# Gated windowed cross-attention, then a gated quantised SiLU feed-forward

A Trainium2 kernel in raw Bass, and a series of changes to it. Each change is traced through the code, then its result is given.

The kernel runs 16 batches of four attention stages, then NC feed-forward passes of 96 units, with one hand-written instruction stream per engine and semaphores as the only order between them. In each stage TensorE writes scores, probability sums and a few projections into PSUM; VectorE softens the scores and takes low halves, ScalarE takes exponentials and high halves, and GpSimd splits probabilities and computes the inverse deviations. Except for the last ones, projections rotate over the three banks of `proj`, and `emptied_proj` and `turned_back` tell TensorE when a bank has been read. The page "PSUM — Partial Sum Buffer" of the Trainium skill says that two engines may not access one bank in the same 32-partition quadrant at once, whatever columns they touch, so waits keep such accesses apart. In the feed-forward, SyncE loads integer weight pieces into two raw slots, GpSimd and ScalarE prepare them, and each down product is added into `oacc` either by VectorE or by ScalarE and GpSimd through `d_part`.

## The inputs

The reference program's inputs, by name, type and shape:

~~~text
x: float32 [16, 128, 1024]
ctx_4096: float32 [16, 128, 1024]
g_xattn: float32 [1]
g_ffn: float32 [1]
L0_xattn_Wq: float32 [128, 128]
L0_xattn_bq: float32 [128]
L0_xattn_Wk: float32 [128, 128]
L0_xattn_bk: float32 [128]
L0_xattn_Wv: float32 [128, 128]
L0_xattn_bv: float32 [128]
L0_xattn_Wo: float32 [128, 128]
L0_xattn_bo: float32 [128]
L0_ffn_gate_w: int32 [1024, 3584]
L0_ffn_gate_z: int32 [8, 3584]
L0_ffn_gate_s: float32 [8, 3584]
L0_ffn_up_w: int32 [1024, 3584]
L0_ffn_up_z: int32 [8, 3584]
L0_ffn_up_s: float32 [8, 3584]
L0_ffn_down_w: int32 [3584, 1024]
L0_ffn_down_z: int32 [28, 1024]
L0_ffn_down_s: float32 [28, 1024]
~~~

## The kernel

This version passes the check below. Parts that the changes do not touch are left out, as marked.

~~~python
import concourse.bass as bass
from concourse import mybir
from contextlib import ExitStack
def flamingo_layer(nc, x_in, ctx_in, g_xattn, g_ffn, WqT, bq, WkT, bk, WvT, bv, WoT, bo,
                   gate_w, gate_z, gate_s, up_w, up_z, up_s, down_w, down_z, down_s, out):
    fp32, fp16, bf16, i32 = mybir.dt.float32, mybir.dt.float16, mybir.dt.bfloat16, mybir.dt.int32
    ALU, ACT, AX = mybir.AluOpType, mybir.ActivationFunctionType, mybir.AxisListType
    P = 128
    B, C, T = x_in.shape
    HEADS, WIN = 8, 16
    HD = C // HEADS
    PAD = WIN // 2
    QB = 32
    KW = QB + WIN
    NJ = T // QB
    HG = 4
    GC = HG * HD
    S = 4
    JQ = NJ // S
    JJ = P // QB
    JG = JQ // JJ
    HALF = 512
    EPS = 1e-5
    MASKED = -1e30
    VW = P // QB
    NV = T // P
    F = gate_w.shape[1]
    NK = T // P
    SC = 2
    NC = F // (P * SC)
    ROWS = B * C
    TB = 1024
    NT = ROWS // TB
    TT = TB // P
    NQT = NT * SC
    QU = 3 * NK
    NU = NQT * QU
    QG = 2 * NK
    QS = QG - 2
    NCT = T // P
    LAG = NK + 3
    D_DVE = (2, 7)
    XS = 256.0
    KH = NK // 2
    NGU = 4 * SC
    ND = 2 * SC
    NPC = NGU + ND
    ctx = ExitStack()
    with ctx:
        def sb(name, shape, dt, stack=ctx):
            return stack.enter_context(nc.sbuf_tensor(name, shape, dt))
        def sem(name):
            return ctx.enter_context(nc.semaphore(name))
        xT = sb("xT", [P, B, 2, NK, P], fp16)
        ident = sb("ident", [P, P], fp32)
        gates = sb("gates", [P, 2], fp32)
        tanh_g = sb("tanh_g", [P, 2], fp32)
        scales = sb("scales", [P, F // P, 3, NK], fp32)
        scale = sb("scale", [P, 2, SC, 3, NK], fp32)
        def as_rows(b, n=1):
            return xT[:, b:b + n].rearrange("p b h k r -> p (b h k r)").bitcast(fp32)
        gu_stage, d_stage = as_rows(B - 4, 4), as_rows(B - 5)
        att = ExitStack()
        ct = sb("ct", [P, T], fp32, att)
        k_hl = sb("k_hl", [P, 2, T], fp16, att)
        vn_hl = sb("vn_hl", [P, NV, HEADS, 2, HD], fp16, att)
        rows = [sb("row0", [P, T], fp32, att)]
        q_hl = [sb("q_hl0", [P, 2, T], fp16, att)]
        km = [sb("km0", [P, 2, HG, T + WIN], fp16, att)]
        vt = [sb("vt0", [P, NJ, HEADS, 2, HD], fp16, att)]
        q_hl.append(sb("q_hl1", [P, 2, T], fp16, att))
        km.append(sb("km1", [P, 2, HG, T + WIN], fp16, att))
        vt.append(sb("vt1", [P, NJ, HEADS, 2, HD], fp16, att))
        rows.append(sb("row1", [P, T], fp32, att))
        p_hl = sb("p_hl", [P, 2, 2 * JQ * 2 * KW + P - 2 * KW], fp16, att)
        pT = sb("pT", [P, 2, 2, JQ * P], fp16, att)
# ... lines 77 to 106 left out
        V_MOVES = 16 * 2 * (VW + 2)
# ... lines 108 to 112 left out
        def sums_at(n):
            at = JQ * KW + JG * HEADS * (n % 2)
            return bank[4][:, 0:JG * HEADS] if n == S * B - 1 else score[0][:, at:at + JG * HEADS]
        att.close()
        raw_w = sb("raw_w", [P, 2, KH, P], i32)
        raw_z = sb("raw_z", [P, 2, KH, P], i32)
        w_int = sb("w_int", [P, 2, SC, 2, NK, P], fp16)
        d_int = sb("d_int", [P, 2, SC, T], fp16)
        acc = sb("acc", [P, 2, 2, TB], fp32)
        h_hi = sb("h_hi", [P, 2, TB], fp16)
        h_lo = sb("h_lo", [P, 2, TB], fp16)
        d_part = sb("d_part", [P, 2, TB], fp32)
        oacc = sb("oacc", [P, NCT, NT, TB], fp32)
        row_dram = nc.dram_tensor("rows_after_attention", (B, P, T), fp32, kind="Internal").ap()
        pair = [ctx.enter_context(nc.psum_tensor(f"bank{n}", [P, 2, HALF], fp32)) for n in range(4)]
        bank = [pair[n // 2][:, n % 2, :] for n in range(8)]
        proj, score, mixed = (bank[0], bank[1], bank[7]), bank[2:4], bank[6]
        turned = [half[:, :].bitcast(fp16) for half in bank[4:6]]
        all_scores = pair[1][:, :, 0:JQ * KW].rearrange("p n (j k) -> p n j k", k=KW)
        all_mixed = mixed[:, 0:JG * HEADS * 2 * HD].rearrange("p (x a d) -> p x a d", a=2, d=HD)
        wv_loaded, wk_loaded, wq_loaded, wo_loaded = (
            sem("wv_loaded"), sem("wk_loaded"), sem("wq_loaded"), sem("wo_loaded"))
        bias_loaded, bv_loaded, gates_loaded = sem("bias_loaded"), sem("bv_loaded"), sem("gates_loaded")
# ... lines 136 to 164 left out
        stored, oacc_zeroed = sem("stored"), sem("oacc_zeroed")
        def tasks_of(b, s):
            v, k, q = ([(kind, b + 1, n) for n in range(2)] if b + 1 < B else [] for kind in "vkq")
            t, o = ([(kind, b - 1, n) for n in range(2)] if b else [] for kind in "to")
            x = [("x", b - 2, 0)] if b >= 2 else []
            x_end = [("x", b - 3, 1)] if b >= 3 else []
            return ((x_end, k[:1], k[1:]), (q[:1], q[1:], t[:1]), (v[:1], v[1:], t[1:]), (x, o[:1], o[1:]))[s]
# ... lines 172 to 190 left out
        LAST_MIX, LAST_T, LAST_X, LAST_O, LAST_TURN = 2, 5, 8, 11, 20
        NEXT_NORM, LAST_ADD, LAST_STD, LAST_NORM, LAST_XT = 4, 12, 13, 16, 21
# ... lines 193 to 200 left out
        ZERO_SUMS_AT, EARLY_TILES = (1, 4, 7, 12, 25, 29, 31, 34), 6
        N_ZERO, N_CAST = 4, 3
# ... lines 203 to 205 left out
        def down_unit(c, u):
            x = u // 3 - LAG
            return None if isinstance(c, int) and NQT * NK * c + x < 0 else x
        def count(c, x, mine):
            own = [r for r in range(NK) if ((r + LAG) % NK in D_DVE) == mine]
            return c * NQT * len(own) + x // NK * len(own) + sum(r <= x % NK for r in own)
        def by_dve(x):
            return (x + LAG) % NK in D_DVE
        def down_emptied(c, x):
            return (d_summed if by_dve(x) else d_scaled), count(c, x, by_dve(x))
        def emptied(c, u):
            before = u - 4
            while True:
# ... lines 219 to 224 left out
                if m < 2:
                    return summed, (cc * NQT + q) * QS + 2 * k + m - 1
                if down_unit(cc, v) is not None:
                    return down_emptied(cc, down_unit(cc, v))
                before -= 4
        def due(c, u, late, last):
            j, at = (u - late) // 8, (u - late) % 8
            if u < late or at or j >= NPC:
                return []
            if j < ND:
                return [(c, NGU + j)]
            return [] if last else [(c + 1, j - ND)]
        left = [("down", x) for x in range(NQT * NK - LAG, NQT * NK)]
        end = []
        for n in range(max(len(left), TT)):
            end += left[n:n + 1] + ([("out", n)] if n < TT else [])
        end += [("out", b) for b in range(TT, B)]
        def end_emptied(n):
            if n < 4:
                return emptied(NC - 1, NU + n)
            kind, x = end[n - 4]
            return (out_ready, x + 1) if kind == "out" else down_emptied(NC - 1, x)
        def passes(one):
            for c in range(NC):
                one(c, c % 2, c == 0, c == NC - 1)
        block = ctx.enter_context(nc.Block())
        @block.sync
        def _(sp):
            def load_x(b):
                if b >= 4:
                    sp.wait_ge(row_kept, 16 * (b - 3))
# ... lines 256 to 303 left out
            for m, v in enumerate((gate_s, up_s)):
                sp.dma_start(gu_stage[m * NK:(m + 1) * NK, 0:F], v).then_inc(s_loaded, 16)
            sp.dma_start(d_stage[0:F // P, :], down_s).then_inc(s_loaded, 16)
            move_k(0)
            load_ctx(1)
            place_v(0)
            place_pads()
            def load_piece(c, n, first=False):
                slot = n % 2
                if not first:
# ... lines 314 to 351 left out
            def one(c, par, first, last):
                for n in range(NGU, NPC):
                    load_piece(c, n)
                    if first and n == NGU + 1:
                        keep_row(B - 1)
                if not last:
                    for n in range(NGU):
                        load_piece(c + 1, n)
            passes(one)
            for b in range(B):
                if b % TT == 0:
                    sp.wait_ge(unit_ready, (NC * NQT - (NT - 1 - b // TT) * SC) * QG)
                sp.dma_start(as_rows(b), row_dram[b]).then_inc(row_back[b // TT], 16)
            for b in range(B):
                sp.wait_ge(out_ready, b + 1)
                sp.dma_start(out[b], as_rows(b)).then_inc(stored, 16)
            sp.wait_ge(stored, 16 * B)
        @block.gpsimd
        def _(pool):
            nc.gpsimd.memset(minus_half[:, :], -0.5).then_inc(consts_made, 1)
            nc.gpsimd.memset(ident[:, :], 0.0).then_inc(consts_made, 1)
            nc.gpsimd.memset(spread[:, :], 0.0).then_inc(consts_made, 1)
            nc.gpsimd.memset(window[:, :], 0.0).then_inc(consts_made, 1)
            nc.gpsimd.memset(ones16[:, :], 1.0).then_inc(zeroed, 1)
            for buf in range(2):
                nc.gpsimd.memset(p_hl[:, buf, 2 * JQ * 2 * KW:], 0.0).then_inc(zeroed, 1)
            def inverse_std(b, which, moments_ready, used, made):
                pool.wait_ge(moments_ready, b + 1)
                if b:
                    pool.wait_ge(used, b)
                one = slice(which, which + 1)
                nc.gpsimd.tensor_scalar(var_eps[:, one], mv[:, which, 1:2], EPS, None, ALU.add)\
                    .then_inc(eps_added[which], 1)
                pool.wait_ge(eps_added[which], b + 1)
                nc.gpsimd.tensor_tensor(rstd[:, one], var_eps[:, one], minus_half[:, :], ALU.pow)\
                    .then_inc(root_taken[which], 1)
                pool.wait_ge(root_taken[which], b + 1)
                nc.gpsimd.tensor_scalar(shift[:, one], mv[:, which, 0:1], rstd[:, one], -1.0, ALU.mult, ALU.mult)\
                    .then_inc(made, 1)
            def set_residual(b):
# ... lines 392 to 394 left out
                nc.gpsimd.tensor_scalar(rows[b % 4][:, :], rows[b % 4][:, :], bo_g[:, 0:1], None, ALU.add)\
                    .then_inc(residual_set, 1)
            def split_p(b, s):
                n, buf = S * b + s, (S * b + s) % 2
                pool.wait_ge(probs_ready, n + 1)
                if n >= 2:
                    pool.wait_ge(probs_turned, n - 1)
                src = pr[:, buf].rearrange("p g x k -> p (g x) k")
                hi, lo = halves_of_p(buf)
                nc.gpsimd.tensor_copy(hi, src).then_inc(p_hi, 1)
                pool.wait_ge(p_hi, n + 1)
                nc.gpsimd.tensor_tensor(lo, src, hi, ALU.subtract).then_inc(p_lo, 1)
# ... lines 407 to 440 left out
                .then_inc(km_zeroed[1], 1)
            for b in range(B):
                for s in range(S):
                    if S * b + s >= 3:
                        normalize(S * b + s - 3)
                    if s == 1 and b >= 2:
                        inverse_std(b - 2, 1, mv2_done, row_normed, shift2_done)
                    if s == 2:
                        set_residual(b)
                    if b == B - 1 and s < N_ZERO:
                        take_zero(0, s)
                    split_p(b, s)
                    if s == 3 and b + 2 < B:
                        inverse_std(b + 2, 0, mv_done, x_normed, shift_done)
            normalize(S * B - 3)
            normalize(S * B - 2)
            inverse_std(B - 2, 1, mv2_done, row_normed, shift2_done)
            normalize(S * B - 1)
            def low_hidden(c, q):
                c, q = (c - 1, NQT - 1) if q < 0 else (c, q)
                pool.wait_ge(h_hi_ready, c * NQT + q + 1)
                nc.gpsimd.tensor_tensor(h_lo[:, q % 2, :], acc[:, q % 2, 0, :], h_hi[:, q % 2, :], ALU.subtract)\
                    .then_inc(h_lo_ready, 1)
            def add_down(c, x):
                n = count(c, x, False)
                pool.wait_ge(d_scaled, n)
                if not isinstance(n, int) or n > 1:
                    pool.wait_ge(d_added, n - 1)
                else:
                    pool.wait_ge(oacc_zeroed, NCT)
                part = d_part[:, (count(0, x, False) - 1) % 2, :]
                into = oacc[:, x % NCT, x // NCT // SC % NT, :]
                nc.gpsimd.tensor_tensor(into, into, part, ALU.add).then_inc(d_added, 1)
            for n in range(N_ZERO, NGU):
                take_zero(0, n)
            def zero_sums(tile):
# ... lines 477 to 480 left out
                if tile == EARLY_TILES:
                    pool.wait_ge(row_kept, 16 * B)
                    pool.wait_ge(emptied_proj, len(low_place))
                nc.gpsimd.memset(oacc[:, tile], 0.0).then_inc(oacc_zeroed, 1)
            def one(c, par, first, last):
                for u in range(NU):
                    for at in due(c, u, 0, last):
                        take_zero(*at)
                    if first and u in ZERO_SUMS_AT:
                        zero_sums(ZERO_SUMS_AT.index(u))
                    if first and u == LAST_STD:
                        inverse_std(B - 1, 1, mv2_done, row_normed, shift2_done)
                    if u % QU == 4 and not (first and u == 4):
                        low_hidden(c, u // QU - 1)
                    x = down_unit(c, u)
                    if u % 3 == 2 and x is not None and not by_dve(x):
                        add_down(c, x)
# ... lines 498 to 503 left out
        def _(act):
            def take_high(kind, b, n):
                if kind == "o":
                    return
                act.wait_ge(projected, done(kind, b, n))
                src = bank_of(kind, b, n)
                if kind == "t":
                    nc.scalar.activation(oT[:, n * HALF:(n + 1) * HALF], src, ACT.Copy).then_inc(turned_back, 1)
                elif kind == "v":
                    if n == 0 and b:
                        act.wait_ge(v_placed, V_MOVES * b)
                    nc.scalar.activation(vn_hl[:, 4 * n:4 * n + 4, :, 0, :],
                                         src.rearrange("p (n h d) -> p n h d", h=HEADS, d=HD), ACT.Copy)\
                        .then_inc(high_taken, 1)
                elif kind == "k":
                    if n == 0 and b:
                        act.wait_ge(k_moved, 128 * b)
                    nc.scalar.activation(k_hl[:, 0, n * HALF:(n + 1) * HALF], src, ACT.Identity, bias=bias[:, 1:2])\
                        .then_inc(high_taken, 1)
                elif kind == "q":
                    nc.scalar.activation(q_hl[b % 2][:, 0, n * HALF:(n + 1) * HALF], src, ACT.Identity, bias=bias[:, 0:1])\
                        .then_inc(high_taken, 1)
                elif kind == "x":
                    nc.scalar.activation(xT[:, b, 0, 4 * n:4 * n + 4, :].rearrange("p k r -> p (k r)"), src,
                                         ACT.Copy, scale=XS).then_inc(high_taken, 1)
            def exp(n):
                act.wait_ge(shifted, n + 1)
                nc.scalar.activation(pr[:, n % 2], pr[:, n % 2], ACT.Exp, scale=HD ** -0.5).then_inc(probs_ready, 1)
            def take_pT(n):
# ... lines 533 to 535 left out
                last.then_inc(pT_ready, 1)
            def norm_x(b):
                act.wait_ge(shift_done, b + 1)
                if b:
                    act.wait_ge(projected, done("o", b - 3, 1) if b >= 3 else done("q", b - 1, 1))
                nc.scalar.activation(xn[:, :], rows[b % 4][:, :], ACT.Identity, bias=shift[:, 0:1], scale=rstd[:, 0:1])\
                    .then_inc(x_normed, 1)
            def norm_row(b):
                act.wait_ge(shift2_done, b + 1)
                if b:
                    act.wait_ge(projected, done("x", b - 1, 1))
                else:
                    act.wait_ge(pad_placed, 128)
                nc.scalar.activation(xr[:, :], rows[b % 4][:, :], ACT.Identity, bias=shift[:, 1:2], scale=rstd[:, 1:2])\
                    .then_inc(row_normed, 1)
            def cast_piece(c, n, par):
                act.wait_ge(zero_taken, c * NPC + n + 1)
                if n < NGU:
                    if not isinstance(c, int) or c >= 2:
                        act.wait_ge(unit_ready, (c - 1) * NQT * QG)
                    k = n // 2 % 2 * KH
                    dst = w_int[:, par, n // 4, n % 2, k:k + KH, :].rearrange("p k i -> p (k i)")
                else:
                    if not isinstance(c, int) or c >= 2:
                        act.wait_ge(down_ready, (c - 1) * NQT * NCT + 1)
                    col = n % 2 * HALF
                    dst = d_int[:, par, (n - NGU) // 2, col:col + HALF]
                nc.scalar.activation(dst, raw_z[:, n % 2].rearrange("p k i -> p (k i)"), ACT.Copy).then_inc(w_cast, 1)
# ... lines 564 to 586 left out
            nc.scalar.activation(scales[:, :, 0:2, :].rearrange("p n m k -> p n (m k)"),
                                 bank[5][:, 0:F // P * 2 * NK].rearrange("p (n mk) -> p n mk", mk=2 * NK),
                                 ACT.Copy).then_inc(s_kept, 1)
            nc.scalar.activation(scales[:, :, 2, :].rearrange("p n t -> p t n"),
                                 bank[4][:, 0:NCT * (F // P)].rearrange("p (t n) -> p t n", t=NCT),
                                 ACT.Copy).then_inc(s_kept, 1)
            for b in range(B):
                for s in range(S):
                    n = S * b + s
                    if s == 0 and b + 1 < B:
                        norm_x(b + 1)
                    first, second, third = tasks_of(b, s)
                    for t in first:
                        take_high(*t)
                    exp(n)
                    for t in second + third:
                        take_high(*t)
                    if n:
                        take_pT(n - 1)
                    if s == 1 and b >= 2:
                        norm_row(b - 2)
                    if b == B - 1 and 1 <= s <= N_CAST:
                        cast_piece(0, s - 1, 0)
            take_pT(S * B - 1)
            for t in end_tasks:
                take_high(*t)
            def take_scales(c, par):
                if not isinstance(c, int) or c >= 2:
                    act.wait_ge(summed, (c - 1) * NQT * QS)
                    act.wait_ge(d_summed, count(c - 1, -1, True))
                nc.scalar.activation(scale[:, par], scales[:, bass.ds(c * SC, SC)], ACT.Copy).then_inc(scale_ready, 1)
            def start(c, u, par):
                q, t, i, k, m = quarter(u)
                act.wait_ge(unit_ready, (c * NQT + q) * QG + m + 1)
                if u == 0:
                    act.wait_ge(scale_ready, c + 1)
                if m == 0 and (not isinstance(c, int) or c > 0 or q >= 2):
                    act.wait_ge(h_lo_ready, c * NQT + q - 1)
                nc.scalar.activation(acc[:, q % 2, m, :], pair[u % 4][:, :, :].rearrange("p h r -> p (h r)"),
                                     ACT.Copy, scale=scale[:, par, i, m, 0:1]).then_inc(acc_started, 1)
            def silu(c, q):
                act.wait_ge(summed, (c * NQT + q + 1) * QS - 1)
                nc.scalar.activation(acc[:, q % 2, 0, :], acc[:, q % 2, 0, :], ACT.Silu, scale=1.0 / XS)\
                    .then_inc(silu_ready, 1)
            def high_hidden(c, q):
                c, q = (c - 1, NQT - 1) if q < 0 else (c, q)
                act.wait_ge(hid_ready, c * NQT + q + 1)
                if not isinstance(c, int) or c > 0 or q >= 2:
                    act.wait_ge(down_ready, (c * NQT + q - 1) * NCT)
                nc.scalar.activation(h_hi[:, q % 2, :], acc[:, q % 2, 0, :], ACT.Copy).then_inc(h_hi_ready, 1)
            def scale_down(c, x, par, slot):
                n = count(c, x, False)
                act.wait_ge(down_ready, c * NQT * NCT + x + 1)
                if not isinstance(n, int) or n > 2:
                    act.wait_ge(d_added, n - 2)
                nc.scalar.activation(d_part[:, (count(0, x, False) - 1) % 2, :],
                                     pair[slot][:, :, :].rearrange("p h r -> p (h r)"), ACT.Copy,
                                     scale=scale[:, par, x // NCT % SC, 2, x % NCT:x % NCT + 1])\
                    .then_inc(d_scaled, 1)
            act.wait_ge(s_kept, 2)
            for n in range(N_CAST, NGU - 2):
                cast_piece(0, n, 0)
            take_scales(0, 0)
            def one(c, par, first, last):
                for u in range(NU):
                    if u % QU < 2:
                        start(c, u, par)
                    if first and u == 1:
                        cast_piece(0, NGU - 2, 0)
                        cast_piece(0, NGU - 1, 0)
                    if first and u == NEXT_NORM:
                        norm_row(B - 2)
                    if first and u == LAST_NORM:
                        norm_row(B - 1)
                    if first and u - 1 in last_at:
                        for t in last_at[u - 1]:
                            take_high(*t)
                    if u % QU == 3 and not (first and u == 3):
                        high_hidden(c, u // QU - 1)
                    if u % QU == QU - 2:
                        silu(c, u // QU)
                    x = down_unit(c, u)
                    if u % 3 == 2 and x is not None and not by_dve(x):
                        scale_down(c, x, par if x >= 0 else 1 - par, u % 4)
                    for cc, n in due(c, u, 5, last):
                        cast_piece(cc, n, 1 - par if n < NGU else par)
                    if u == NU - 3 and not last:
                        take_scales(c + 1, 1 - par)
            passes(one)
            high_hidden(NC, -1)
            for n, (kind, x) in enumerate(end):
                if kind == "down" and not by_dve(x):
                    scale_down(NC - 1, x, 1, n % 4)
        @block.vector
        def _(dve):
            def moments(b, which, s_stats, s_mv):
                for n in range(2):
                    nc.vector.bn_stats(out=stats[:, which, n, :], in_=rows[b % 4][:, n * HALF:(n + 1) * HALF])\
                        .then_inc(s_stats, 1)
                dve.wait_ge(s_stats, 2 * b + 2)
                nc.vector.bn_aggr(out=mv[:, which, :], in_=stats[:, which, :, :]).then_inc(s_mv, 1)
            def moments_x(b):
                dve.wait_ge(x_loaded[b % 2], 16 * (b // 2 + 1))
                if b:
                    dve.wait_ge(shift_done, b)
                moments(b, 0, stats_done, mv_done)
            def moments_row(b):
                dve.wait_ge(emptied_proj, low_done("o", b, 1))
                if b:
                    dve.wait_ge(shift2_done, b)
                moments(b, 1, stats2_done, mv2_done)
            def soften(b, s):
                n, buf = S * b + s, (S * b + s) % 2
                dve.wait_ge(scores_ready, n + 1)
                nc.vector.tensor_reduce(rmax[:, buf], all_scores, AX.X, ALU.max).then_inc(max_ready, 1)
                if n >= 3:
                    invert_sums(n - 3)
                dve.wait_ge(max_ready, n + 1)
                if n >= 2:
                    dve.wait_ge(p_lo, n - 1)
                nc.vector.tensor_tensor(pr[:, buf], all_scores,
                                        rmax[:, buf].unsqueeze(3).to_broadcast([P, 2, JQ, KW]),
                                        ALU.subtract).then_inc(shifted, 1)
            def invert_sums(n):
                dve.wait_ge(sums_ready, n + 1)
                if n >= 2:
                    dve.wait_ge(normalized, n - 1)
                nc.vector.reciprocal(rinv[:, n % 2], sums_at(n)).then_inc(sums_inverted, 1)
            def take_mix(n):
                dve.wait_ge(mix_ready, n + 1)
                if n >= 2:
                    dve.wait_ge(normalized, n - 1)
                nc.vector.tensor_reduce(o_sum[:, n % 2], all_mixed.rearrange("p x a d -> p x d a"), AX.X, ALU.add)\
                    .then_inc(mix_taken, 1)
            def take_low(kind, b, n):
                src = bank_of(kind, b, n)
                if kind == "o":
                    dve.wait_ge(projected, done(kind, b, n))
                    if n == 0:
                        dve.wait_ge(residual_set, b + 1)
                    row = rows[b % 4][:, n * HALF:(n + 1) * HALF]
                    nc.vector.scalar_tensor_tensor(out=row, in0=src, scalar=tanh_g[:, 0:1], in1=row,
                                                   op0=ALU.mult, op1=ALU.add).then_inc(emptied_proj, 1)
                    return
                if kind == "t":
                    return
                dve.wait_ge(high_taken, high_done(kind, b, n))
                if kind == "v":
                    hi, lo = (vn_hl[:, 4 * n:4 * n + 4, :, part, :] for part in range(2))
                    nc.vector.tensor_tensor(lo, src.rearrange("p (n h d) -> p n h d", h=HEADS, d=HD), hi,
                                            ALU.subtract).then_inc(emptied_proj, 1)
                elif kind == "k":
                    hi, lo = (k_hl[:, part, n * HALF:(n + 1) * HALF] for part in range(2))
                    nc.vector.scalar_tensor_tensor(out=lo, in0=src, scalar=bias[:, 1:2], in1=hi,
                                                   op0=ALU.add, op1=ALU.subtract).then_inc(emptied_proj, 1)
                elif kind == "q":
                    hi, lo = (q_hl[b % 2][:, part, n * HALF:(n + 1) * HALF] for part in range(2))
                    nc.vector.scalar_tensor_tensor(out=lo, in0=src, scalar=bias[:, 0:1], in1=hi,
                                                   op0=ALU.add, op1=ALU.subtract).then_inc(emptied_proj, 1)
                elif kind == "x":
                    hi, lo = (xT[:, b, part, 4 * n:4 * n + 4, :].rearrange("p k r -> p (k r)") for part in range(2))
                    nc.vector.scalar_tensor_tensor(out=lo, in0=src, scalar=XS, in1=hi,
                                                   op0=ALU.mult, op1=ALU.subtract).then_inc(emptied_proj, 1)
# ... lines 750 to 753 left out
            for t in first_tasks:
                take_low(*t)
            dve.wait_ge(pad_hi, 1)
            nc.vector.scalar_tensor_tensor(out=v_pad[:, :, 1, :], in0=bv_all.rearrange("p (h d) -> p h d", d=HD),
                                           scalar=-1.0, in1=v_pad[:, :, 0, :],
                                           op0=ALU.mult, op1=ALU.subtract).then_inc(pad_lo, 1)
            dve.wait_ge(gates_ready, 1)
            for b in range(B):
                for s in range(S):
                    n = S * b + s
                    soften(b, s)
                    first, second, third = tasks_of(b, s)
                    for t in first:
                        take_low(*t)
                    if n >= 2:
                        take_mix(n - 2)
                    for t in second + third:
                        take_low(*t)
                    if s == 0 and b >= 2:
                        moments_row(b - 2)
                    if s == 3 and b + 2 < B:
                        moments_x(b + 2)
            dve.wait_ge(sums_ready, S * B - 1)
            invert_sums(S * B - 3)
            invert_sums(S * B - 2)
            take_mix(S * B - 2)
            for t in end_tasks:
                take_low(*t)
            moments_row(B - 2)
            take_mix(S * B - 1)
            invert_sums(S * B - 1)
            def add_unit(c, u, par):
                q, t, i, k, m = quarter(u)
                n = (c * NQT + q) * QS + 2 * k + m - 2
                dve.wait_ge(unit_ready, (c * NQT + q) * QG + 2 * k + m + 1)
                if k == 1:
                    dve.wait_ge(acc_started, (c * NQT + q) * 2 + m + 1)
                else:
                    dve.wait_ge(summed, n - 1)
                into = acc[:, q % 2, m, :]
                nc.vector.scalar_tensor_tensor(
                    out=into, in0=pair[u % 4][:, :, :].rearrange("p h r -> p (h r)"),
                    scalar=scale[:, par, i, m, k:k + 1], in1=into, op0=ALU.mult, op1=ALU.add).then_inc(summed, 1)
            def hidden(c, q):
                dve.wait_ge(silu_ready, c * NQT + q + 1)
                dve.wait_ge(summed, (c * NQT + q + 1) * QS)
                nc.vector.scalar_tensor_tensor(out=acc[:, q % 2, 0, :], in0=acc[:, q % 2, 1, :], scalar=1.0 / XS,
                                               in1=acc[:, q % 2, 0, :], op0=ALU.mult, op1=ALU.mult)\
                    .then_inc(hid_ready, 1)
            def add_down(c, x, par, slot):
                n = count(c, x, True)
                dve.wait_ge(down_ready, c * NQT * NCT + x + 1)
                if not isinstance(n, int) or n > 1:
                    dve.wait_ge(d_summed, n - 1)
                else:
                    dve.wait_ge(oacc_zeroed, NCT)
                into = oacc[:, x % NCT, x // NCT // SC % NT, :]
                src = pair[slot][:, :, :].rearrange("p h r -> p (h r)")
                by = scale[:, par, x // NCT % SC, 2, x % NCT:x % NCT + 1]
                nc.vector.scalar_tensor_tensor(out=into, in0=src, scalar=by, in1=into,
                                               op0=ALU.mult, op1=ALU.add).then_inc(d_summed, 1)
            def finish(b, slot):
                dve.wait_ge(out_turned, b + 1)
                if b % TT == 0:
                    dve.wait_ge(row_back[b // TT], 16 * TT)
                nc.vector.scalar_tensor_tensor(
                    out=as_rows(b), in0=pair[slot][:, :, :].rearrange("p h r -> p (h r)"), scalar=tanh_g[:, 1:2],
                    in1=as_rows(b), op0=ALU.mult, op1=ALU.add).then_inc(out_ready, 1)
            def one(c, par, first, last):
                for u in range(NU):
                    if u % 3 < 2 and u % QU >= 3:
                        add_unit(c, u, par)
                    if first and u - 1 in last_at:
                        for t in last_at[u - 1]:
                            take_low(*t)
                    if first and u == LAST_ADD:
                        moments_row(B - 1)
                    x = down_unit(c, u)
                    if u % 3 == 2 and x is not None and by_dve(x):
                        add_down(c, x, par if x >= 0 else 1 - par, u % 4)
                    if u % QU == QU - 1:
                        hidden(c, u // QU)
# ... lines 836 to 842 left out
        def _(pe):
            def project(kind, b, n):
                to = bank_of(kind, b, n)
                if (kind, b, n) not in last_pair and place[kind, b, n] >= len(proj):
                    pe.wait_ge(*bank_emptied(*tasks[place[kind, b, n] - len(proj)]))
                half = slice(n * HALF, (n + 1) * HALF)
                if kind == "v":
                    if n == 0:
                        pe.wait_ge(ctx_loaded, 16 * (b + 1))
                    for m in range(4):
                        at = (4 * n + m) * P
                        last = nc.tensor.matmul(to[:, m * C:(m + 1) * C], ct[:, at:at + P], wv[:, :], start=True, stop=True)
                elif kind == "k":
                    if n == 0:
                        pe.wait_ge(ctx_loaded, 16 * (b + 1))
                    last = nc.tensor.matmul(to[:, :], wk[:, :], ct[:, half],
                                            start=True, stop=True)
                elif kind == "q":
                    pe.wait_ge(x_normed, b + 1)
                    last = nc.tensor.matmul(to[:, :], wq[:, :], xn[:, half], start=True, stop=True)
                elif kind == "t":
                    pe.wait_ge(normalized, S * b + 2 * n + 2)
                    for g in range(4):
                        last = nc.tensor.transpose(to[:, g * P:(g + 1) * P], on[:, 4 * n + g, :], ident[:, :])
                elif kind == "o":
                    pe.wait_ge(*bank_emptied("t", b, n))
                    last = nc.tensor.matmul(to[:, :], wo[:, :], oT[:, half], start=True, stop=True)
                elif kind == "x":
                    pe.wait_ge(row_normed, b + 1)
                    for k in range(4):
                        f = (4 * n + k) * P
                        last = nc.tensor.transpose(to[:, k * P:(k + 1) * P], xr[:, f:f + P], ident[:, :])
                last.then_inc(projected, 1)
# ... lines 876 to 903 left out
            def add_up(n):
                pe.wait_ge(pT_ready, n + 1)
                for jg in range(JG):
                    for h in range(HEADS):
                        x = jg * HEADS + h
                        at = (jg * HG + h % HG) * P
                        last = nc.tensor.matmul(sums_at(n)[:, x:x + 1], pT[0:2 * KW, n % 2, h // HG, at:at + P],
                                                ones16[0:2 * KW, :], start=True, stop=True, skip_group_check=True)
                last.then_inc(sums_ready, 1)
            def mix(n):
                b, s = n // S, n % S
# ... lines 915 to 947 left out
            for n in range(F // P):
                last = nc.tensor.transpose(bank[5][:, n * 2 * NK:(n + 1) * 2 * NK], gu_stage[0:2 * NK, n * P:(n + 1) * P],
                                           ident[0:2 * NK, 0:2 * NK])
            for n in range(NCT):
                last = nc.tensor.transpose(bank[4][:, n * (F // P):(n + 1) * (F // P)],
                                           d_stage[0:F // P, n * P:(n + 1) * P], ident[0:F // P, 0:F // P])
            last.then_inc(s_turned, 1)
            for b in range(B):
                for s in range(S):
                    n = S * b + s
                    if n:
                        pe.wait_ge(shifted, n)
                    if n >= 3:
                        add_up(n - 3)
                    scores(b, s)
                    first, second, third = tasks_of(b, s)
                    for t in first + second:
                        project(*t)
                    if n >= 2:
                        mix(n - 2)
                    for t in third:
                        project(*t)
                    if n == 1:
                        pe.wait_ge(s_kept, 2)
                    if n:
                        turn_probs(n - 1)
            pe.wait_ge(shifted, S * B)
            add_up(S * B - 3)
            add_up(S * B - 2)
            mix(S * B - 2)
            turn_probs(S * B - 1)
            for t in end_tasks:
                project(*t)
            def integer_product(dst, weights, rows_of):
                for h in range(2):
                    for part in range(2):
# ... lines 984 to 986 left out
            def gate_up(c, u, par):
                q, t, i, k, m = quarter(u)
                if t == 0 and k in (0, KH):
                    pe.wait_ge(w_cast, c * NPC + 4 * i + (1 + m if k == 0 else 3 + m))
                half = TT // 2
                integer_product(pair[u % 4], w_int[:, par, i, m, k, :],
                                lambda h, part: xT[:, t * TT + h * half:t * TT + (h + 1) * half, part, k, :])\
                    .then_inc(unit_ready, 1)
            def down(c, x, par, slot):
                q, i = x // NCT, x // NCT % SC
                if x % NCT == 0:
                    pe.wait_ge(h_lo_ready, c * NQT + q + 1)
                    if q // SC % NT == 0:
                        pe.wait_ge(w_cast, c * NPC + NGU + 2 * i + 2)
                col = x % NCT * P
                integer_product(pair[slot], d_int[:, par, i, col:col + P],
                                lambda h, part: (h_hi, h_lo)[part][:, q % 2, h * HALF:(h + 1) * HALF])\
                    .then_inc(down_ready, 1)
            def turn_out(b, slot):
                if b % TT == 0:
                    x = NQT * NCT - 1 - (NT - 1 - b // TT) * SC * NCT
                    pe.wait_ge(d_summed, count(NC - 1, x, True))
                    pe.wait_ge(d_added, count(NC - 1, x, False))
                r = b % TT * P
                for ct_ in range(NCT):
# ... lines 1012 to 1014 left out
            def one(c, par, first, last):
                for u in range(NU):
                    x = down_unit(c, u)
                    if first and u in last_at:
                        if emptied(c, u):
                            pe.wait_ge(*emptied(c, u))
                        for t in last_at[u]:
                            project(*t)
                    if first and u == LAST_MIX:
                        mix(S * B - 1)
                        add_up(S * B - 1)
                    if u % 3 == 2 and x is None:
                        continue
                    if first and u - 4 in last_at:
                        pe.wait_ge(*bank_emptied(*last_at[u - 4][-1]))
                    if first and u == 0:
                        for t in tasks[n_ring - len(proj):n_ring]:
                            pe.wait_ge(*bank_emptied(*t))
                    if first and u == 1:
                        pe.wait_ge(sums_inverted, S * B - 1)
                    if first and u == LAST_MIX + 1:
                        pe.wait_ge(mix_taken, S * B)
                    if first and u == LAST_MIX + 4:
                        pe.wait_ge(sums_inverted, S * B)
                    wait = emptied(c, u)
                    if wait:
                        pe.wait_ge(*wait)
                    if u % 3 < 2:
                        gate_up(c, u, par)
                    else:
                        down(c, x, par if x >= 0 else 1 - par, u % 4)
# ... lines 1046 to 1052 left out
_INS = ['x', 'ctx_4096', 'g_xattn', 'g_ffn', 'L0_xattn_Wq', 'L0_xattn_bq', 'L0_xattn_Wk', 'L0_xattn_bk',
# ... lines 1054 to 1056 left out
_TRANSPOSED = ('L0_xattn_Wq', 'L0_xattn_Wk', 'L0_xattn_Wv', 'L0_xattn_Wo')
def kernel(**inputs):
# ... lines 1059 to 1064 left out
    for name in _INS:
# ... lines 1066 to 1068 left out
        args.append(nc.dram_tensor(f"in_{name}_dram", a.shape, _mybir.dt.from_np(a.dtype), kind="ExternalInput").ap())
    args.append(nc.dram_tensor("out_0_dram", (16, 128, 1024), _mybir.dt.float32, kind="ExternalOutput").ap())
# ... lines 1071 to 1074 left out
~~~

## The check

Each version is built for the chip and then run in the instruction-level simulator with its race detector on. The run must end, and the outputs must be finite and agree with the reference within bounds. A version can fail by a data race (a PSUM bank conflict among them), a semaphore race, a deadlock, NaN or inf, wrong values, a read of memory that it has not written, or a refusal by the build. The simulator fills memory that was never written with NaN and refuses most reads of bytes that still belong to an earlier tile.

## Change 1, to the kernel above

~~~diff
--- before.py
+++ after.py
@@ -593,16 +593,18 @@
             for b in range(B):
                 for s in range(S):
                     n = S * b + s
-                    if s == 0 and b + 1 < B:
-                        norm_x(b + 1)
-                    first, second, third = tasks_of(b, s)
-                    for t in first:
+                    behind_scores, behind_mix, behind_turn = tasks_of(b, s)
+                    for t in behind_scores:
                         take_high(*t)
                     exp(n)
-                    for t in second + third:
+                    for t in behind_mix:
                         take_high(*t)
                     if n:
                         take_pT(n - 1)
+                    for t in behind_turn:
+                        take_high(*t)
+                    if s == 0 and b + 1 < B:
+                        norm_x(b + 1)
                     if s == 1 and b >= 2:
                         norm_row(b - 2)
                     if b == B - 1 and 1 <= s <= N_CAST:
@@ -762,12 +764,14 @@
                 for s in range(S):
                     n = S * b + s
                     soften(b, s)
-                    first, second, third = tasks_of(b, s)
-                    for t in first:
+                    if n:
+                        for t in tasks_of((n - 1) // S, (n - 1) % S)[2]:
+                            take_low(*t)
+                    for t in tasks_of(b, s)[0]:
                         take_low(*t)
                     if n >= 2:
                         take_mix(n - 2)
-                    for t in second + third:
+                    for t in tasks_of(b, s)[1]:
                         take_low(*t)
                     if s == 0 and b >= 2:
                         moments_row(b - 2)
@@ -776,6 +780,8 @@
             dve.wait_ge(sums_ready, S * B - 1)
             invert_sums(S * B - 3)
             invert_sums(S * B - 2)
+            for t in tasks_of(B - 1, S - 1)[2]:
+                take_low(*t)
             take_mix(S * B - 2)
             for t in end_tasks:
                 take_low(*t)
@@ -960,17 +966,19 @@
                     if n >= 3:
                         add_up(n - 3)
                     scores(b, s)
-                    first, second, third = tasks_of(b, s)
-                    for t in first + second:
+                    behind_scores, behind_mix, behind_turn = tasks_of(b, s)
+                    for t in behind_scores:
                         project(*t)
                     if n >= 2:
                         mix(n - 2)
-                    for t in third:
+                    for t in behind_mix:
                         project(*t)
                     if n == 1:
                         pe.wait_ge(s_kept, 2)
                     if n:
                         turn_probs(n - 1)
+                    for t in behind_turn:
+                        project(*t)
             pe.wait_ge(shifted, S * B)
             add_up(S * B - 3)
             add_up(S * B - 2)
~~~

The change moves each stage's third task group behind `turn_probs` on TensorE and behind `take_pT` on ScalarE, defers its `take_low` until after the next `soften`, and moves `norm_x` to the stage's end. Two things are to be checked: whether every `bank_emptied` wait in `project` is met without a cycle through `soften`, and whether `emptied_proj` still rises in the order `low_done` assumes.

Each group of `tasks_of` holds at most one task, and `proj` has three banks. `project` waits for the task three places back: the same group of the previous stage, or an older task. For the third group of stage n that is at worst the third group of n-1, which VectorE now reads just after `soften` of stage n. That `soften` waits for `scores_ready` n+1, `sums_ready` n-2, `normalized` n-4 and `p_lo` n-1; TensorE issues `add_up(n - 3)` and `scores(b, s)` before any `project` of the stage, and the other two counts belong to earlier stages, so no cycle closes. A "t" bank is read by ScalarE behind `take_pT(n - 1)`, whose `turn_probs(n - 1)` precedes the `project`. `norm_x(b + 1)` ends stage s = 0 and feeds the "q" tasks of s = 1.

VectorE's order is third of n-1, first of n, second of n. Concatenated over stages, this is the order in which TensorE projects. Thirds of stages 0 to 62 are taken at n = 1 to 63, and stage 63's before `end_tasks`, so each task that raises `emptied_proj` (a "t" task does not) raises it once, in its place. `moments_row(b - 2)` still follows the `("o", b - 2, 1)` read within stage (b, 0).

Verdict: it passes the check.

Result: the version passed the check.

## Change 2, on top of change 1

~~~diff
--- before.py
+++ after.py
@@ -777,7 +777,6 @@
                         moments_row(b - 2)
                     if s == 3 and b + 2 < B:
                         moments_x(b + 2)
-            dve.wait_ge(sums_ready, S * B - 1)
             invert_sums(S * B - 3)
             invert_sums(S * B - 2)
             for t in tasks_of(B - 1, S - 1)[2]:
~~~

The change removes VectorE's wait for `sums_ready` to reach `S * B - 1` before the two `invert_sums` calls that follow the attention loop. Two things are to be checked: whether each remaining `invert_sums` wait covers the columns that `sums_at` returns, and whether the read in `invert_sums(S * B - 3)` is kept apart from the `add_up(S * B - 2)` writes to the bank of `score[0]`.

S * B is 64. `invert_sums(61)` waits for `sums_ready` 62, raised by the last matmul of `add_up(61)`, and reads columns 400:416 of `score[0]`. `invert_sums(62)` waits for 63 and reads columns 384:400. Each wait covers the columns it reads.

`score[0]` is `bank[2]`, and both column ranges lie in it, over all 128 partitions. Inside the loop the read is fenced: `soften` inverts sums after `scores_ready` and before raising `shifted`, which TensorE awaits before its next `add_up`. After the loop TensorE runs `pe.wait_ge(shifted, S * B)`, `add_up(S * B - 3)`, `add_up(S * B - 2)`. The last waits only for `pT_ready` 63, which ScalarE raises in stage 63. `shifted` 64 comes from `soften` of stage 63, ahead of `invert_sums(61)` on VectorE, so neither count covers that read.

Once `add_up(61)` raises `sums_ready` to 62, VectorE starts reading columns 400:416 while TensorE goes on to write column 384 of the same bank in the same quadrants. TensorE's next printed `sums_inverted` wait comes at u == 1 of the feed-forward. The two accesses collide.

Verdict: it fails with a data race.

Result: the version failed with a data race.

~~~text
PsumBankConflict: PSUM bank conflict (core 0): PE WRITE(bank1) and the earlier DVE READ(bank1) both use PSUM bank 2, partitions 0-31, and nothing orders them: the earlier instruction is DVE instruction #496 and engine PE is only synchronized with DVE instructions through #492. Two engines may not access one 2048-byte PSUM bank within the same 32-partition quadrant at the same time, reads included and whether or not their bytes overlap (here partitions 0-127 on DVE and 0-127 on PE): the bank is one single-ported RAM per partition and the hardware does not arbitrate. On trn2 the NEFF runs to completion and NRT reports TRAINIUM_NC_ERROR_TYPE_PSUM_COLLISION (NRT_EXEC_COMPLETED_WITH_ERR, code 1004), a colliding read can return corrupted data and a colliding Activation or DVE write is mostly dropped; measured for every pairing of a PE write, an Activation read or write and a DVE read or write in one block, clean across quadrants and across banks. Order the two with a semaphore wait, or put them on different banks. (neuron-cc's scheduler fences such pairs, in a pass concourse does not run; Tile serializes the accesses to each PSUM bank.)
[cut]
~~~

## Change 3, to the kernel above

~~~diff
--- before.py
+++ after.py
@@ -39,7 +39,9 @@
     QS = QG - 2
     NCT = T // P
     LAG = NK + 3
-    D_DVE = (2, 7)
+    FIRST_LATE = NQT * NK - LAG
+    LATE_DVE = (FIRST_LATE + 2, FIRST_LATE + 5, FIRST_LATE + 9, FIRST_LATE + 10)
+    D_DVE, D_DMA = (7,), (0, 3, 5)
     XS = 256.0
     KH = NK // 2
     NGU = 4 * SC
@@ -59,6 +61,8 @@
         scale = sb("scale", [P, 2, SC, 3, NK], fp32)
         def as_rows(b, n=1):
             return xT[:, b:b + n].rearrange("p b h k r -> p (b h k r)").bitcast(fp32)
+        def columns(n):
+            return as_rows(TT, TT).rearrange("p (b t) -> p b t", b=TT)[:, :, n * P:(n + 1) * P]
         gu_stage, d_stage = as_rows(B - 4, 4), as_rows(B - 5)
         att = ExitStack()
         ct = sb("ct", [P, T], fp32, att)
@@ -123,6 +127,7 @@
         h_lo = sb("h_lo", [P, 2, TB], fp16)
         d_part = sb("d_part", [P, 2, TB], fp32)
         oacc = sb("oacc", [P, NCT, NT, TB], fp32)
+        d_more = sb("d_more", [P, 2, TB], fp32)
         row_dram = nc.dram_tensor("rows_after_attention", (B, P, T), fp32, kind="Internal").ap()
         pair = [ctx.enter_context(nc.psum_tensor(f"bank{n}", [P, 2, HALF], fp32)) for n in range(4)]
         bank = [pair[n // 2][:, n % 2, :] for n in range(8)]
~~~

The change sets `D_DVE` to `(7,)`, which shifts one residue of down units to ScalarE and GpSimd, and adds `FIRST_LATE`, `LATE_DVE`, `D_DMA`, `columns` and the buffer `d_more`. Two things are to be checked: whether `d_more` fits in SBUF beside the other live buffers, and whether the `d_summed`, `d_scaled` and `d_added` counts and the `d_part` slots follow the new split.

The printed tensors outside `att` are `xT` and `oacc` at 65,536 bytes per partition each, `w_int` and `acc` at 16,384 each, `d_int` and `d_part` at 8,192 each, `raw_w`, `raw_z`, `h_hi` and `h_lo` at 4,096 each, and 912 bytes of small ones. `scales` takes at most 3,072, since `F // P * 2 * NK` must fit in 512 columns of `bank[5]`. With 8,192 for `d_more` the sum is at most 208,784. The Trainium skill's page "SBUF — State Buffer" leaves 224 - 16, about 208 KiB. `d_more` is declared after `oacc`, and no line reads or writes it.

LAG is 11, so `by_dve(x)` now holds for x % 8 == 4 only. `count` derives its lists from `D_DVE`: 4 VectorE units per pass and 28 others. `scale_down`, both `add_down` bodies, `down_emptied`, `take_scales` and `turn_out` all use it. The slot `(count(0, x, False) - 1) % 2` keeps its parity across passes because 28 is even, and `d_added` n - 2 frees it. The tile `oacc[:, x % NCT]` follows the same residue, so each tile has a single accumulating engine.

Verdict: it passes the check.

Result: the version passed the check.
